# A change to a kernel

A Trainium2 kernel in raw Bass. Each change is traced through the code before it is run; then its result is given, and at the end why.

## The inputs

From the reference program:

~~~python
kernel_name = 'mk_flamingo_gated_d4_seqx_r8_5169d8'
~~~

The reference program's inputs, by name, type and shape:

~~~text
x: float32 [8, 128, 128]
ctx_1024: float32 [8, 128, 128]
g_xattn: float32 [4]
g_ffn: float32 [4]
L0_xattn_Wi_w: float32 [8, 384]
L0_xattn_Wi_b: float32 [8]
L0_xattn_Wf_w: float32 [8, 384]
L0_xattn_Wf_b: float32 [8]
L0_xattn_gn_w: float32 [128]
L0_xattn_gn_b: float32 [128]
L0_ffn_Wg: float32 [128, 8]
L0_ffn_W_in: float32 [8, 128, 512]
L0_ffn_W_out: float32 [8, 256, 128]
L1_xattn_W: float32 [128, 256]
L1_xattn_b: float32 [128]
L1_ffn_w_gate: float32 [384, 128]
L1_ffn_w_up: float32 [384, 128]
L1_ffn_w_down: float32 [128, 384]
L2_xattn_Wk1: float32 [16, 128, 8]
L2_xattn_Wv1: float32 [16, 128, 8]
L2_xattn_Wq1: float32 [16, 128, 8]
L2_xattn_Wo1: float32 [128, 128]
L2_xattn_bo1: float32 [128]
L2_xattn_Wk2: float32 [16, 128, 8]
L2_xattn_Wv2: float32 [16, 128, 8]
L2_xattn_Wq2: float32 [16, 128, 8]
L2_xattn_Wo2: float32 [128, 128]
L2_xattn_bo2: float32 [128]
L2_xattn_Wf: float32 [128, 128]
L2_xattn_bf: float32 [128]
L2_xattn_g1: float32 [128]
L2_xattn_b1: float32 [128]
L2_xattn_g2: float32 [128]
L2_xattn_b2: float32 [128]
L2_xattn_g3: float32 [128]
L2_xattn_b3: float32 [128]
L2_ffn_router_w: float32 [8, 128]
L2_ffn_w13: float32 [8, 128, 512]
L2_ffn_w2: float32 [8, 256, 128]
L3_xattn_Wq: float32 [128, 128]
L3_xattn_bq: float32 [128]
L3_xattn_Wk: float32 [128, 128]
L3_xattn_bk: float32 [128]
L3_xattn_Wv: float32 [128, 128]
L3_xattn_bv: float32 [128]
L3_xattn_Wo: float32 [128, 128]
L3_xattn_bo: float32 [128]
L3_ffn_gate_W: float32 [128, 8]
L3_ffn_W1: float32 [8, 128, 64]
L3_ffn_b1: float32 [8, 64]
L3_ffn_W2: float32 [8, 64, 128]
L3_ffn_b2: float32 [8, 128]
L3_ffn_Ws1: float32 [128, 64]
L3_ffn_bs1: float32 [64]
L3_ffn_Ws2: float32 [64, 128]
L3_ffn_bs2: float32 [128]
L3_ffn_route_scale: float32 []
~~~

## The kernel

This version passes the check below. Parts that the changes do not touch are left out, as marked.

~~~python
from contextlib import ExitStack
import concourse.bass as bass
from concourse import mybir
F32 = mybir.dt.float32
F16 = mybir.dt.float16
BF16 = mybir.dt.bfloat16
I16 = mybir.dt.int16
I32 = mybir.dt.int32
ALU = mybir.AluOpType
ACT = mybir.ActivationFunctionType
AX = mybir.AxisListType
NB = 8
P = 128
D = 128
NE = 8
F = 256
CAP = 320
I1 = 384
H0, D0 = 8, 16
HA, DA = 16, 8
SLOT0, SLOTA = 64, 32
PSUM_BANKS, BANK = 8, 512
MASKED = -1.0e30
MAGIC = 12582912.0
QMAX = 32767.0
QMAX4 = 7.0
FPS = 2
HALF = 4
CUTS = [(0, 512), (512, 1536), (1536, 2560), (2560, 3072)]
NORMS = {"x0_norm": 1e-5, "x0_group": 1e-5, "x1_norm": 1e-5, "x1_out": 1e-5, "f1_down": 1e-5, "a_wo": 1e-6,
         "b_wo": 0.25e-6, "b_f": 1e-6, "b_last": 1e-5, "x3_norm": 1e-5, "c_wo": 1e-5}
EPS = sorted(set(NORMS.values()))
NORM_OF = {"x0_z": "x0_norm", "f0_z": "x0_group", "x1_z": "x1_norm", "f1_z": "x1_out", "x2_z": "f1_down",
           "a_norm": "a_wo", "b_norm": "b_wo", "b_last": "b_f", "f2_z": "b_last", "x3_z": "x3_norm", "f3_z": "c_wo"}
Z_STAGES = ("x0_z", "f0_z", "x1_z", "f1_z", "x2_z", "f2_z", "x3_z", "f3_z")
T_STAGES = tuple(s[:2] + "_t" for s in Z_STAGES)
ATT = ["stack", "max", "again", "exp", "av", "back", "wt"]
CHAINS = {
# ... lines 39 to 61 left out
BATCHES = [(b, b, b // HALF) for b in range(NB)]
EXPERTS = [((e, g), e, g) for g in range(FPS) for e in range(NE)]
HALVES = [(g, 0, g) for g in range(FPS)]
ITEMS = {
# ... lines 66 to 70 left out
PLACE = {
# ... lines 72 to 118 left out
def schedule():
    steps = []
    for phase, names in CHAINS.items():
        items = [item for item, _, _ in ITEMS.get(phase, [(0, 0, 0)])]
        for name in names:
            steps += [(place, name, item) for place, item in zip(PLACE[name], items)]
    return [("setup", 0)] + [(name, item) for _, name, item in sorted(steps, key=lambda step: step[0])]
UNITS = {
# ... lines 127 to 141 left out
def psum_units(stage, item):
    if stage == "x0_gate":
        return ["gates"] if item == 0 else []
    return UNITS.get(stage, [])
WARM = {
# ... lines 147 to 165 left out
class Banks:
    def __init__(self, order, psum, full, free):
        self.psum, self.full, self.free = psum, full, free
        self.place = {}
        n = 0
        for stage, item in order:
            for name in psum_units(stage, item):
                self.place[stage, item, name] = (n % PSUM_BANKS, n // PSUM_BANKS)
                n += 1
    def tile(self, *key):
        k, _ = self.place[key]
        return self.psum[:, k * BANK:(k + 1) * BANK]
    def take(self, pe, *key):
        k, turn = self.place[key]
        if turn:
            pe.wait_ge(self.free[k], turn)
        return self.psum[:, k * BANK:(k + 1) * BANK]
    def freed(self, *key):
        k, turn = self.place[key]
        return self.free[k], turn + 1
    def filled_at(self, *key):
        k, turn = self.place[key]
        return self.full[k], turn + 1
    def fill(self, ins, *key):
        ins.then_inc(self.full[self.place[key][0]], 1)
    def filled(self, eng, *key):
        k, turn = self.place[key]
        eng.wait_ge(self.full[k], turn + 1)
    def emptied(self, eng, *key):
        k, turn = self.place[key]
        eng.wait_ge(self.free[k], turn + 1)
    def get(self, eng, *key):
        self.filled(eng, *key)
        return self.tile(*key)
class Chain:
    def __init__(self, eng, own):
        self.eng, self.own, self.count, self.last = eng, own, {}, None
    def do(self, ins, sem=None):
        sem = self.own if sem is None else sem
        if isinstance(sem, tuple):
            ins.then_inc(sem[0], 1)
            self.last = sem
            return
        ins.then_inc(sem, 1)
        n = self.count[sem.name] = self.count.get(sem.name, 0) + 1
        self.last = (sem, n)
    def sync(self):
        self.eng.wait_ge(*self.last)
def bc(ap, shape):
    return ap.to_broadcast(list(shape))
def gated_stack(nc, t):
    order = schedule()
    with ExitStack() as ctx:
        def sb(name, shape, dt=F32):
            return ctx.enter_context(nc.sbuf_tensor(name, shape, dt))
        sems = {}
        def sem(name):
            if name not in sems:
                sems[name] = ctx.enter_context(nc.semaphore(name))
            return sems[name]
        x = sb("x", [P, NB, D])
        z = sb("z", [P, NB, D])
        zT = sb("zT", [P, NB, P])
        zTh = sb("zTh", [P, NB, P], F16)
        zTl = sb("zTl", [P, NB, P], F16)
        c = sb("c", [P, NB, D])
        cT = sb("cT", [P, NB, P])
        ident = sb("ident", [P, P])
        ident16 = sb("ident16", [P, P], F16)
        identb = sb("identb", [P, P], BF16)
        ones = sb("ones", [P, P])
# ... lines 237 to 247 left out
        split = {"f0": sb("split0", [P, 2 * NE * 2 * F // 2]), "f2": sb("split2", [P, 2 * NE * 2 * F // 2])}
        phase = sb("phase", [P, 8192])
        work = sb("work", [P, 4096])
        win = stage_f32[:, :].rearrange("p (e f) -> p e f", e=NE)
        winh = {k: t_[:, 0:NE * F].bitcast(F16).rearrange("p (e f) -> p e f", e=NE) for k, t_ in split.items()}
        winl = {k: t_[:, NE * F:2 * NE * F].bitcast(F16).rearrange("p (e f) -> p e f", e=NE) for k, t_ in split.items()}
        def carve(region, *tiles):
            at_, out = 0, []
            for shape, dt in tiles:
                n = 1
                for k in shape:
                    n *= k
                words = n if dt == F32 else n // 2
                v_ = region[:, at_:at_ + words]
                if dt != F32:
                    v_ = v_.bitcast(dt)
                names = " ".join("abcd"[:len(shape)])
                if len(shape) > 1:
                    v_ = v_.rearrange(f"p ({names}) -> p {names}", **{"abcd"[i]: shape[i] for i in range(1, len(shape))})
                out.append(v_)
                at_ += words
            assert at_ <= region.shape[1]
            return out
        ctx_kv = stage_f32[:, :].rearrange("p (b l d) -> p b l d", b=NB, l=4)
        wout = sb("wout", [P, NE, 2, D])
        wout16 = sb("wout16", [P, 2, NE, 2, D], F16)
        t1 = sb("t1", [P, NB, D])
        t1f = t1[:, :, :].rearrange("p b d -> p (b d)")
        wif = t1f[0:2 * H0, 0:3 * D]
        late = sb("late", [P, NB * (HA * (DA + 1) + SLOTA - DA - 1)])
        w1 = late[:, 0:2 * D]
        w1T = sb("w1T", [P, 2, D])
        cmean = sb("cmean", [P, NB])
        cmeanB = sb("cmeanB", [P, NB, P])
        at = sb("at", [P, NB, D])
        wq8 = phase[:, 5888:5888 + 9 * D].rearrange("p (i c d) -> p i c d", i=3, c=3)
        w8T = sb("w8T", [P, 3, I1])
        w8s = sb("w8s", [P, 3, 12])
# ... lines 286 to 299 left out
        b32 = sb("b32", [2 * NE, D])
        b16 = sb("b16", [2 * NE, 2, D], F16)
        ws1 = sb("ws1", [P, 64])
        ws2 = sb("ws2", [64, D])
        bs1 = sb("bs1", [64, 1])
        rscale = sb("rscale", [P, 1])
        sel = sb("sel", [2 * NE, 2, 4, P], F16)
        gate16 = sb("gate16", [P, NB, 2, NE], F16)
        bs2 = sb("bs2", [P, 1])
        bs2g = sb("bs2g", [P, 1])
        vecs = ["L0_xattn_gn_w", "L0_xattn_gn_b", "L2_xattn_g2", "L2_xattn_b2", "L2_xattn_g3", "L2_xattn_b3", "L3_xattn_bo"]
        rows = sb("rows", [P, len(vecs), D])
        biases = ["L1_xattn_b", "L2_xattn_bo1", "L2_xattn_bo2", "L2_xattn_bf", "L3_xattn_bq", "L3_xattn_bk", "L3_xattn_bv", "bq2"]
        bias16 = sb("bias16", [P, len(biases), D], F16)
        minus16 = sb("minus16", [P, P], F16)
        g1c = sb("g1c", [P, 1])
        b1c = sb("b1c", [P, 2])
        bias32 = phase[0:2, 8192 - len(biases) * D:8192].rearrange("p (i d) -> p i d", i=len(biases))
        def vec(name):
            return rows[:, vecs.index(name), :]
# ... lines 320 to 322 left out
        rstd = sb("rstd", [P, NB])
        gi = sb("gi", [P, NB, H0])
        gf = sb("gf", [P, NB, H0])
        ga = sb("ga", [P, NB, H0])
        gb = sb("gb", [P, NB, H0])
        cs = sb("cs", [P, NB, H0])
        aT = sb("aT", [NB * H0, P])
        mT = sb("mT", [NB * H0, P])
        mm = sb("mm", [P, NB, H0])
        floor = sb("floor", [P, NB, H0])
        nrm = sb("nrm", [P, 2, H0])
        cm = sb("cm", [P, NB * H0])
        hv = sb("hv", [P, NB, H0])
        hr = sb("hr", [P, NB, H0])
        lg = sb("lg", [P, NB, NE])
        pr = sb("pr", [P, NB, NE])
        p2 = sb("p2", [P, NB, NE])
        eq = sb("eq", [P, NB, NE])
        top = sb("top", [P, NB, 1])
        oh = sb("oh", [P, 2, NB, NE])
        inc = sb("inc", [P, NE, 2, NB])
        gate = sb("gate", [P, NB, NE])
        gsum = sb("gsum", [P, NB, 1])
        mx = sb("mx", [P, 2])
        magic = sb("magic", [P, 1])
        unmagic = sb("unmagic", [P, 1])
        primer = sb("primer", [P, 1])
        gmax = sb("gmax", [P, 2])
        part = sb("part", [P, 2, NB])
        q_cols = ["x", "up", "gate", "prod", "out"]
        q_scale = sb("q_scale", [P, len(q_cols)])
        q_unit = sb("q_unit", [P, len(q_cols)])
        q_step = sb("q_step", [P, len(q_cols)])
        q_inv = sb("q_inv", [P, len(q_cols)])
        q_last = sb("q_last", [P, 1])
        qs = sb("qs", [P, NB, HA, SLOTA], F16)
        ks = sb("ks", [P, NB, HA, SLOTA], F16)
        rden = sb("rden", [P, 2, HA])
        t2 = c
        hh = t1
        acc = at
        mst, am, q0, k0, qk0, avT0, sq = carve(
            phase, ((NB * H0, SLOT0), F16), ((2, 8, P), F16), ((2, H0, SLOT0), F16),
            ((2, H0, SLOT0), F16), ((2, 8, P), F16), ((2, 2, P), F32), ((2, D), F32))
        up, gt, uq_ = carve(phase, ((3, NB * P), F32), ((3, NB * P), F32), ((3 * NB * P,), F16))
        uq = uq_.bitcast(I16)
        xq = c[:, :, :].rearrange("p b d -> p (b d)")
        pT, qkT = carve(phase, ((2, 4, 4, P), F32), ((NB, 8, P), F16))
        act, hidh, hidl = carve(work, ((2, 2, BANK), F32), ((2, 2, BANK), F16), ((2, 2, BANK), F16))
        gq = work[:, 0:1536].bitcast(I16)
        pq = work[:, 1536:3072].bitcast(I16)
        n0 = D0 + 1
        v0, ast = carve(work, ((NB, H0 * n0 + SLOTA - n0), F32), ((NB * H0, SLOT0), F16))
        at_names = ("a_wt", "b_qt", "b_wt", "b_ft", "c_wt")
        sg, *at_tiles = carve(split["f0"], ((3, NB * P), F32), *[((P,), F32)] * len(at_names))
        sgf = sg[:, :, :].rearrange("p c q -> p (c q)")
        sig32 = sgf.bitcast(I32)
        gtf = gt[:, :, :].rearrange("p c q -> p (c q)")
        h3s = [carve(split[f], ((5, BANK), F32))[0] for f in ("f0", "f2")]
        atT = dict(zip(at_names, at_tiles))
        avT, q32 = carve(wout[:, :, :, :].rearrange("p e c d -> p (e c d)"), ((2, 4, P), F32), ((2, 3, D), F32))
        q2T = cmeanB[:, HALF:NB, :].rearrange("p b q -> p (b q)").bitcast(F16).rearrange("p (n j q) -> p n j q", n=2, j=4)
        (vAw,) = carve(late, ((NB, HA * (DA + 1) + SLOTA - DA - 1), F32))
        vA = vAw[:, :, 0:HA * (DA + 1)].rearrange("p b (h d) -> p b h d", h=HA)
        (dec,) = carve(split["f2"], ((4, 4, P), F32))
        dec = dec.rearrange("p (b j) h q -> p b j h q", b=2)
        gT = cmeanB[0:2 * NE, 0:HALF, :].rearrange("p b q -> p (b q)").bitcast(F16).rearrange("p (b q) -> p b q", b=NB)
        q_of = {n: i for i, n in enumerate(q_cols)}
        def col(tile, name, n=1):
            return tile[:, q_of[name]:q_of[name] + n]
        psum = ctx.enter_context(nc.psum_tensor("psum", [P, PSUM_BANKS * BANK], F32))
        full = [sem(f"bank{k}_full") for k in range(PSUM_BANKS)]
        free = [sem(f"bank{k}_free") for k in range(PSUM_BANKS)]
        banks = Banks(order, psum, full, free)
        def turns(*stages):
            return {o: n for n, o in enumerate(o for o in order if o[0] in stages)}
        route_turn = turns("f0_route", "f2_route")
        up_turn = turns("f0_up", "f2_up")
        down_turn = turns("f0_down", "f2_down")
        assert [(s[:2], b) for s, b in up_turn] == [(s[:2], b) for s, b in down_turn]
        norms_ = [o for o in order if o[0] in NORMS]
        norm_turn = {o: n + 1 for n, o in enumerate(norms_)}
        pt_turn = {(s[0], b): n for n, (s, b) in enumerate(o for o in order if o[0] in ("a_exp", "b_exp", "c_exp"))}
        back_users = [(s, b) for s, b in order if s in ("a_back", "b_back", "c_back")]
        back_turn = turns("a_back", "b_back", "c_back")
        pt_users = [(s, b) for s, b in order if s in ("a_av", "b_av", "c_av")]
        assert list(pt_turn) == [(s[0], b) for s, b in pt_users]
        def groups(tile, n):
            return tile.rearrange("p (i g) q -> p g i q", g=n)
        def as16(tile):
            return tile.bitcast(F16)
        done = sem("stored")
        n_loads = {}
        block = ctx.enter_context(nc.Block())
        loads = [
# ... lines 418 to 463 left out
        def loaded(eng, *groups):
            for g in groups:
                eng.wait_ge(sem("loaded_" + g), n_loads[g])
# ... lines 467 to 483 left out
        def _(pool):
            ch = Chain(pool, sem("pool_step"))
            def rsqrt(col, ready):
                pool.wait_ge(*ready)
                ch.do(pool.tensor_tensor(rstd[:, col:col + 1], mv[:, col, 1:2], mhalf[:, 0:1], ALU.pow), sem("rstd_ready"))
            for stage, b in order:
                if stage == "setup":
# ... lines 491 to 499 left out
                    ch.do(pool.memset(maskQ[:, :, :], 0.0))
                    ch.do(pool.memset(v0[:, :, 0:H0 * n0].rearrange("p b (h d) -> p b h d", h=H0)[:, :, :, D0:n0], 1.0))
                    ch.do(pool.memset(v0[:, :, H0 * n0:H0 * n0 + SLOTA - n0], 0.0))
                    ch.sync()
                    ch.do(pool.affine_select(out=tri[:, :], in_=tri[:, :], compare_op=ALU.is_ge, fill=0.0,
# ... lines 505 to 518 left out
                elif stage == "x0_split":
# ... lines 520 to 526 left out
                    if b == 0:
                        pool.wait_ge(sem("cm_ready"), 1)
                    ch.do(pool.tensor_tensor(v0[:, b, 0:H0 * n0].rearrange("p (h d) -> p h d", h=H0)[:, :, 0:D0], cb,
                                             bc(cm[:, b * H0:(b + 1) * H0].unsqueeze(2), [P, H0, D0]), ALU.subtract), sem("v0_ready"))
                    if b == 0:
# ... lines 532 to 608 left out
        def _(pe):
            mm_ = nc.tensor.matmul
            tr = nc.tensor.transpose
            def one(out, a, b_):
                return mm_(out, a, b_, start=True, stop=True)
            def add_bias(out, first, n=1):
                return mm_(out, minus16[:, :], bias16[:, first:first + n, :].rearrange("p i d -> p (i d)"), start=True, stop=False)
            def plus(out, a, b_):
                return mm_(out, a, b_, start=False, stop=True)
            def to_T(key, b):
                pe.wait_ge(sem(key[:2] + "_z"), b + 1)
                u = banks.take(pe, key, b, "u")
                banks.fill(tr(u[:, 0:P], z[:, b, :], ident[:, :]), key, b, "u")
            for stage, b in order:
                if stage == "setup":
# ... lines 624 to 628 left out
                if stage == "setup":
                    loaded(pe, "c")
                    for i in range(2):
                        u = banks.take(pe, "setup", 0, f"ctx{i}")
                        for j in range(4):
                            last = tr(u[:, j * P:(j + 1) * P], c[:, 4 * i + j, :], ident[:, :])
                        banks.fill(last, "setup", 0, f"ctx{i}")
                    loaded(pe, "wif")
                    u = banks.take(pe, "setup", 0, "gate_w")
                    for j in range(3):
                        last = tr(u[:, j * 2 * H0:(j + 1) * 2 * H0], wif[:, j * D:(j + 1) * D], ident[0:2 * H0, 0:2 * H0])
                    banks.fill(last, "setup", 0, "gate_w")
                elif stage == "w1":
                    loaded(pe, "l1")
                    u = banks.take(pe, stage, b, "u")
                    for j in range(2):
                        last = tr(u[:, j * D:(j + 1) * D], w1[:, j * D:(j + 1) * D], ident[:, :])
                    banks.fill(last, stage, b, "u")
                    loaded(pe, "l2")
                    u = banks.take(pe, stage, b, "bq")
                    banks.fill(one(u[0:2, 0:D], b1c[:, :], wB[:, 0, :]), stage, b, "bq")
                elif stage == "w8":
                    pe.wait_ge(sem("w8_ready"), b + 1)
                    u = banks.take(pe, stage, b, "u")
                    for j in range(3):
                        last = tr(u[:, j * P:(j + 1) * P], wq8[:, b, j, :], ident[:, :])
                    banks.fill(last, stage, b, "u")
                elif stage == "router":
                    loaded(pe, "l1")
                    u = banks.take(pe, stage, b, "u")
                    banks.fill(tr(u[:, 0:NE], router[:, :], ident[0:NE, 0:NE]), stage, b, "u")
                elif stage in T_STAGES:
                    to_T(stage, b)
                elif stage == "x0_gate":
                    if b == 0:
                        u0 = banks.take(pe, "x0_gate", 0, "gates")
                        for i in range(2):
                            banks.emptied(pe, "setup", 0, f"ctx{i}")
                        pe.wait_ge(sem("w_kv_ready"), 1)
                    o = u0[:, b * 2 * H0:(b + 1) * 2 * H0]
                    mm_(o, cT[:, b, :], wifT[:, 1, :], start=True, stop=False)
                    banks.emptied(pe, "x0_t", b, "u")
                    last = mm_(o, zT[:, b, :], wifT[:, 0, :], start=False, stop=True)
                    if b == NB - 1:
                        banks.fill(last, "x0_gate", 0, "gates")
                elif stage == "x0_forget":
                    pe.wait_ge(sem("const_ready"), 1)
                    pe.wait_ge(sem("log_forget"), 1)
                    u = banks.take(pe, stage, 0, "csum")
                    banks.fill(one(u[:, 0:NB * H0], tri[:, :], gf[:, :, :]), stage, 0, "csum")
                    banks.emptied(pe, stage, 0, "csum")
                    u = banks.take(pe, stage, 0, "at")
                    banks.fill(tr(u[0:NB * H0, 0:P], ga[:, :, :].rearrange("p b h -> p (b h)"), ident[:, :]), stage, 0, "at")
                    pe.wait_ge(sem("mT_ready"), 1)
                    u = banks.take(pe, stage, 0, "m")
                    banks.fill(tr(u[:, 0:NB * H0], mT[:, :], ident[0:NB * H0, 0:NB * H0]), stage, 0, "m")
                elif stage == "x0_stack":
                    if b == 0:
                        pe.wait_ge(sem("ident16_ready"), 2)
                    pe.wait_ge(sem("q0_ready"), b + 1)
                    pe.wait_ge(sem("k0_ready"), b + 1)
                    u = as16(banks.take(pe, stage, b, "qk"))
                    for i, st in enumerate((q0, k0)):
                        for j in range(4):
                            o = (4 * i + j) * P
                            last = tr(u[:, o:o + P], st[:, b % 2, 2 * j:2 * j + 2, :].rearrange("p h s -> p (h s)"), ident16[:, :])
                    banks.fill(last, stage, b, "qk")
                    u = as16(banks.take(pe, stage, b, "am"))
                    pe.wait_ge(sem("am_ready"), 1)
                    for i, st in enumerate((ast, mst)):
                        for j in range(4):
                            h = b * H0 + 2 * j
                            o = (4 * i + j) * P
                            last = tr(u[:, o:o + P], st[:, h:h + 2, :].rearrange("p h s -> p (h s)"), ident16[:, :])
                    banks.fill(last, stage, b, "am")
                elif stage == "x0_score":
                    if b == 0:
                        pe.wait_ge(sem("ident16_ready"), 2)
                    banks.emptied(pe, "x0_stack", b, "am")
                    us = [banks.take(pe, stage, b, f"e{g}") for g in range(2)]
                    for g in range(2):
                        mm_(us[g], identb[:, :], maskT[:, :, :].rearrange("p h q -> p (h q)"), start=True, stop=False)
                    for j in range(4):
                        for g in range(2):
                            r = 64 * g
                            last = mm_(us[g][:, j * P:(j + 1) * P], am[r:r + 6, b % 2, j, :], am[r:r + 6, b % 2, 4 + j, :],
                                       start=False, stop=(j == 3))
                            if j == 3:
                                banks.fill(last, stage, b, f"e{g}")
                    banks.emptied(pe, "x0_stack", b, "qk")
                    us = [banks.take(pe, stage, b, f"s{g}") for g in range(2)]
                    for j in range(4):
                        for g in range(2):
                            r = 64 * g
                            last = one(us[g][:, j * P:(j + 1) * P], qk0[r:r + 48, b % 2, 4 + j, :], qk0[r:r + 48, b % 2, j, :])
                            if j == 3:
                                banks.fill(last, stage, b, f"s{g}")
                elif stage == "x0_value":
                    pe.wait_ge(sem("v0_ready"), b + 1)
                    u = banks.take(pe, stage, b, "u")
                    for g in range(2):
                        banks.emptied(pe, "x0_score", b, f"s{g}")
                        for j in range(4):
                            h = 2 * j + g
                            last = one(u[32 * j:32 * j + SLOTA, g * P:(g + 1) * P], v0[:, b, h * n0:h * n0 + SLOTA], dec[:, b % 2, g, j, :])
                    banks.fill(last, stage, b, "u")
                elif stage == "x0_back":
                    banks.emptied(pe, "x0_value", b, "u")
                    u = banks.take(pe, stage, b, "u")
                    for g in range(2):
                        last = tr(u[:, g * P:(g + 1) * P], avT0[:, b % 2, g, :], ident[:, :])
                    banks.fill(last, stage, b, "u")
                elif stage in ("f0_route", "f2_route", "f3_route"):
                    w = {"f0_route": wg0, "f2_route": routerT, "f3_route": wg3}[stage]
                    if stage == "f2_route" and b == 0:
                        banks.emptied(pe, "router", 0, "u")
                    if stage == "f3_route":
                        loaded(pe, "l3")
                    own = range(NB) if stage == "f0_route" else range(HALF * b, HALF * (b + 1))
                    u = banks.take(pe, stage, b, "logit")
                    for i, b_ in enumerate(own):
                        banks.emptied(pe, stage[:2] + "_t", b_, "u")
                        last = one(u[:, i * NE:(i + 1) * NE], zT[:, b_, :], w[:, :])
                    banks.fill(last, stage, b, "logit")
                elif stage == "f0_count":
                    pe.wait_ge(sem("oh_ready"), 1)
                    pe.wait_ge(sem("tri_less"), 1)
                    picks = oh[:, :, :, :].rearrange("p k b e -> p e k b")
                    for name, weight in (("total", ones), ("cum", tri)):
                        u = banks.take(pe, stage, 0, name)[:, 0:2 * NB * NE].rearrange("p (e k b) -> p e k b", e=NE, k=2)
                        banks.fill(one(u, weight[:, :], picks), stage, 0, name)
                elif stage == "f3_gt":
                    pe.wait_ge(sem("gate16_ready"), b + 1)
                    u = as16(banks.take(pe, stage, b, "gt"))
                    for j in range(4):
                        last = tr(u[0:2 * NE, j * P:(j + 1) * P], gate16[:, 4 * b + j, :, :].rearrange("p t e -> p (t e)"), ident16[:, :])
                    banks.fill(last, stage, b, "gt")
                elif stage in ("f0_up", "f2_up"):
# ... lines 767 to 773 left out
                    for i, name in enumerate(("a0", "g0", "a1", "g1")):
                        u = banks.take(pe, stage, b, name)
                        f = (i // 2) * P + (i % 2) * F
                        mm_(u, winh[stage[:2]][:, e, f:f + P], xh, start=True, stop=False)
                        mm_(u, winh[stage[:2]][:, e, f:f + P], xl, start=False, stop=False)
                        last = mm_(u, winl[stage[:2]][:, e, f:f + P], xh, start=False, stop=True)
                        banks.fill(last, stage, b, name)
                elif stage in ("f0_down", "f2_down"):
# ... lines 782 to 788 left out
                    for j in range(4):
                        for k in range(2):
                            for i, (h_, w_) in enumerate(((hidh, 0), (hidh, 1), (hidl, 0))):
                                last = mm_(u[:, j * D:(j + 1) * D], h_[:, n % 2, k, j * P:(j + 1) * P], wout16[:, w_, e, k, :],
                                           start=(k == 0 and i == 0), stop=(k == 1 and i == 2))
                    banks.fill(last, stage, b, "u")
                elif stage == "x1_out":
# ... lines 796 to 802 left out
                    add_bias(u[:, 0:D], 0)
                    mm_(u[:, 0:D], zT[:, b, :], w1T[:, 0, :], start=False, stop=False)
                    banks.fill(mm_(u[:, 0:D], cmeanB[:, b, :], w1T[:, 1, :], start=False, stop=True), stage, b, "u")
                elif stage in ("f1_scale", "f1_gate", "f1_prod", "f1_out"):
                    i = ("f1_scale", "f1_gate", "f1_prod", "f1_out").index(stage) + 1
# ... lines 808 to 822 left out
                elif stage == "f1_down":
                    pe.wait_ge(sem("o_odd" if b // 2 % 2 else "o_even"), b // 4 + 1)
                    u = banks.take(pe, stage, b, "u")
                    for k in range(3):
                        last = mm_(u[:, 0:D], sg[:, k, b * P:(b + 1) * P], w8T[:, 2, k * P:(k + 1) * P], start=(k == 0), stop=(k == 2))
                    banks.fill(last, stage, b, "u")
                elif stage == "ctx_kv":
# ... lines 830 to 849 left out
                elif stage in ("b_qt", "b_ft"):
# ... lines 851 to 853 left out
                    u = banks.take(pe, stage, b, "t")
                    banks.fill(tr(u[:, 0:P], t1[:, b, :], ident[:, :]), stage, b, "t")
                elif stage == "b_q":
                    banks.emptied(pe, "b_qt", b, "t")
# ... lines 858 to 860 left out
                elif stage in ("a_stack", "b_stack", "c_stack"):
# ... lines 862 to 865 left out
                    else:
                        banks.emptied(pe, m + "_kv", b, "qkv")
                    u = as16(banks.take(pe, stage, b, "qk"))
                    for i, st in enumerate((qs, ks)):
                        for j in range(4):
                            o = (4 * i + j) * P
                            last = tr(u[:, o:o + P], st[:, b, 4 * j:4 * j + 4, :].rearrange("p h s -> p (h s)"), ident16[:, :])
                    banks.fill(last, stage, b, "qk")
                elif stage in ("a_max", "b_max", "c_max"):
                    m = stage[0]
                    banks.emptied(pe, m + "_stack", b, "qk")
                    for pair in ((0, 1), (2, 3)):
                        us = {i: banks.take(pe, stage, b, f"s{i}") for i in pair}
                        if m == "a":
                            for i in pair:
                                mm_(us[i], identb[:, :], maskQ[:, :, :].rearrange("p h q -> p (h q)"), start=True, stop=False)
                        for j in range(4):
                            for i in pair:
                                r = 32 * i
                                last = mm_(us[i][:, j * P:(j + 1) * P], qkT[r:r + DA, b, j, :], qkT[r:r + DA, b, 4 + j, :],
                                           start=(m != "a"), stop=(j == 3 or m != "a"))
                                if j == 3:
                                    banks.fill(last, stage, b, f"s{i}")
                elif stage in ("a_again", "b_again", "c_again"):
                    m = stage[0]
                    for j in range(4):
                        banks.emptied(pe, m + "_max", b, f"s{j}")
                    u = as16(banks.take(pe, stage, b, "q"))
                    for j in range(4):
                        last = tr(u[:, j * P:(j + 1) * P], qs[:, b, 4 * j:4 * j + 4, :].rearrange("p h s -> p (h s)"), ident16[:, :])
                    banks.fill(last, stage, b, "q")
                elif stage in ("a_exp", "b_exp", "c_exp"):
# ... lines 898 to 900 left out
                    for pair in ((0, 1), (2, 3)):
                        us = {i: banks.take(pe, stage, b, f"t{i}") for i in pair}
                        for j in range(4):
                            for i in pair:
                                r = 32 * i
                                last = one(us[i][:, j * P:(j + 1) * P], qkT[r:r + n, b, 4 + j, :], q2T[r:r + n, pt_turn[m, b] % 2, j, :])
                                if j == 3:
                                    banks.fill(last, stage, b, f"t{i}")
                elif stage in ("a_av", "b_av", "c_av"):
# ... lines 910 to 912 left out
                    for j in range(4):
# ... lines 914 to 917 left out
                        for i in range(4):
                            h = 4 * i + j
                            last = one(u[32 * i:32 * i + SLOTA, j * P:(j + 1) * P], vAw[:, b, h * (DA + 1):h * (DA + 1) + SLOTA], pT[:, n % 2, j, i, :])
                    banks.fill(last, stage, b, "av")
                elif stage in ("a_back", "b_back", "c_back"):
                    pe.wait_ge(*banks.freed(stage[0] + "_av", b, "av"))
                    u = banks.take(pe, stage, b, "back")
                    for j in range(4):
                        last = tr(u[:, j * P:(j + 1) * P], avT[:, pt_turn[stage[0], b] % 2, j, :], ident[:, :])
                    banks.fill(last, stage, b, "back")
                elif stage in ("a_wt", "b_wt", "c_wt"):
                    pe.wait_ge(*banks.freed(stage[0] + "_back", b, "back"))
                    u = banks.take(pe, stage, b, "t")
                    banks.fill(tr(u[:, 0:P], at[:, b, :], ident[:, :]), stage, b, "t")
                elif stage in ("a_wo", "b_wo", "c_wo"):
                    m = stage[0]
# ... lines 934 to 963 left out
                elif stage == "f3_down":
                    pe.wait_ge(sem("b16_ready"), 1)
                    u = banks.take(pe, stage, b, "o")
                    for i in range(2):
                        mm_(u, b16[:, i, :], gT[:, 4 * b:4 * b + 4, :].rearrange("p b q -> p (b q)"), start=(i == 0), stop=False)
                    banks.emptied(pe, "f3_up", b, "h4")
                    mm_(u, ws2[:, :], h3s[b][0:64, 4, :], start=False, stop=False)
                    for k in range(4):
                        banks.emptied(pe, "f3_gate", b, f"gate{k}")
                        last = mm_(u, w32[:, k, :], h3s[b][:, k, :], start=False, stop=(k == 3))
                    banks.fill(last, stage, b, "o")
                elif stage == "f3_back":
                    banks.emptied(pe, "f3_down", b, "o")
                    u = banks.take(pe, stage, b, "back")
                    for j in range(4):
                        last = tr(u[:, j * P:(j + 1) * P], t1[:, 4 * b + j, :], ident[:, :])
                    banks.fill(last, stage, b, "back")
        @block.scalar
        def _(act_):
            ch = Chain(act_, sem("act_step"))
            A = nc.scalar.activation
            def heads(src):
                return src.rearrange("p (h d) -> p h d", h=HA)
            def twice(out, src, signal=None):
                ch.do(A(out, bc(src.unsqueeze(2), [P, HA, 2, DA]), ACT.Copy), signal)
            def copy_free(stage, b, name, out, view, room=None):
                u = banks.get(act_, stage, b, name)
                if room is not None:
                    act_.wait_ge(*room)
                ch.do(A(out, view(u), ACT.Copy), banks.freed(stage, b, name))
            for stage, b in order:
                if stage == "setup":
                    act_.wait_ge(sem("ident_ready"), 1)
                    ch.do(A(ident16[:, :], ident[:, :], ACT.Copy), sem("ident16_ready"))
                    ch.do(A(identb[:, :], ident[:, :], ACT.Copy), sem("ident16_ready"))
                    for i in range(2):
                        copy_free(stage, b, f"ctx{i}", cT[:, 4 * i:4 * i + 4, :], lambda u: u.rearrange("p (b q) -> p b q", b=4))
                    copy_free(stage, b, "gate_w", wifT[:, :, :], lambda u: u[:, 0:6 * H0].rearrange("p (i g) -> p i g", i=3))
                elif stage == "x0_gate" and b == HALF:
                    loaded(act_, "x0")
                    ch.do(A(tg[:, :], tg[:, :], ACT.Tanh), sem("tg_ready"))
                elif stage == "w1":
# ... lines 1006 to 1009 left out
                    ch.do(A(bias16[0:2, :, :], bias32, ACT.Copy), sem("bias_high"))
                    copy_free(stage, b, "u", w1T[:, :, :], lambda u: u[:, 0:2 * D].rearrange("p (i g) -> p i g", i=2))
                elif stage == "w8":
                    copy_free(stage, b, "u", w8T[:, b, :], lambda u: u[:, 0:I1])
                elif stage == "router":
                    copy_free(stage, b, "u", routerT[:, :], lambda u: u[:, 0:NE])
                elif stage in T_STAGES:
                    copy_free(stage, b, "u", zT[:, b, :], lambda u: u[:, 0:P])
                    if stage in ("f0_t", "f2_t"):
                        ch.sync()
                        ch.do(A(zTh[:, b, :], zT[:, b, :], ACT.Copy), sem("zTh_ready"))
                elif stage == "x0_split":
                    if b == 0:
                        loaded(act_, "c")
                        act_.wait_ge(sem("stack_zeros"), 1)
                    cb = c[:, b, :].rearrange("p (h d) -> p h d", h=H0)
                    kk = k0[:, b % 2, :, :]
                    ch.do(A(kk[:, :, 0:D0], cb, ACT.Copy))
                    ch.do(A(kk[:, :, 2 * D0:3 * D0], cb, ACT.Copy), sem("k0_high"))
                elif stage in ("split0", "split2"):
                    f = "f0" if stage == "split0" else "f2"
                    if b == 0:
                        loaded(act_, *(("win", "wout") if f == "f0" else ("win2",)))
                        if f == "f2":
                            banks.filled(act_, "x0_value", NB - 1, "u")
                    if f == "f0":
                        ch.do(A(wout16[:, 0, b, :, :], wout[:, b, :, :], ACT.Copy))
                    ch.do(A(winh[f][:, b, :], win[:, b, :], ACT.Copy), sem("win_high"))
                elif stage == "split_out":
                    if b == 0:
                        loaded(act_, "win2")
                        banks.filled(act_, "f0_down", list(down_turn)[NE * FPS - 1][1], "u")
                    ch.do(A(wout16[:, 0, b, :, :], wout[:, b, :, :], ACT.Copy), sem("wout_high"))
                elif stage in ("f0_cut", "f2_cut"):
                    n = up_turn[stage[:2] + "_up", b]
                    for k in range(2):
                        banks.emptied(act_, stage[:2] + "_up", b, f"g{k}")
                        if n >= 2 and k == 0:
                            banks.filled(act_, *list(down_turn)[n - 2], "u")
                        ch.do(A(hidh[:, n % 2, k, :], act[:, n % 2, k, :], ACT.Copy), sem("hid_high"))
                elif stage == "x0_forget":
                    act_.wait_ge(sem("abs_f"), 1)
                    ch.do(A(ga[:, :, :], ga[:, :, :], ACT.Exp, scale=-1.0))
                    ch.sync()
                    ch.do(A(gb[:, :, :], ga[:, :, :], ACT.Ln, bias=1.0), sem("softplus"))
                    banks.emptied(act_, stage, 0, "m")
                    ch.do(A(floor[:, :, :], gb[:, :, :], ACT.Exp, scale=-1.0), sem("floor_ready"))
                elif stage == "x0_stack":
                    copy_free(stage, b, "qk", qk0[:, b % 2, :, :], lambda u: as16(u).rearrange("p (s q) -> p s q", s=8),
                              banks.filled_at("x0_score", b - 2, "s1") if b >= 2 else None)
                    copy_free(stage, b, "am", am[:, b % 2, :, :], lambda u: as16(u).rearrange("p (s q) -> p s q", s=8))
                elif stage == "x0_score":
                    for j in range(2):
                        u = banks.get(act_, stage, b, f"e{j}")
                        if b >= 2 and j == 0:
                            banks.filled(act_, "x0_value", b - 2, "u")
                        ch.do(A(dec[:, b % 2, j, :, :], u.rearrange("p (h q) -> p h q", h=4), ACT.Exp), banks.freed(stage, b, f"e{j}"))
                elif stage == "x0_value":
                    copy_free(stage, b, "u", avT0[:, b % 2, :, :], lambda u: u[:, 0:2 * P].rearrange("p (g q) -> p g q", g=2),
                              banks.filled_at("x0_back", b - 2, "u") if b >= 2 else None)
                elif stage == "x0_back":
                    u = banks.get(act_, stage, b, "u")[:, 0:2 * P].rearrange("p (g j r) -> p g j r", g=2, j=4)
                    if b >= 2:
                        act_.wait_ge(sem("hv_ready"), b - 1)
                    ch.do(A(sq[:, b % 2, :].rearrange("p (g j d) -> p g j d", g=2, j=4), u[:, :, :, 0:D0], ACT.Square), sem("sq_ready"))
                elif stage in ("f0_route", "f2_route", "f3_route"):
                    bs = slice(0, NB) if stage == "f0_route" else slice(HALF * b, HALF * (b + 1))
                    if stage == "f3_route":
                        u = banks.get(act_, stage, b, "logit")[:, 0:HALF * NE].rearrange("p (b e) -> p b e", b=HALF)
                        ch.do(A(pr[:, bs, :], u, ACT.Exp, scale=-1.0), banks.freed(stage, b, "logit"))
                    else:
                        banks.emptied(act_, stage, b, "logit")
                        ch.do(A(pr[:, bs, :], lg[:, bs, :], ACT.Exp), sem("route_exp"))
                    if stage == "f3_route" and b == 0:
                        loaded(act_, "l3")
                        ch.do(A(b16[:, 0, :], b32[:, :], ACT.Copy), sem("b16_high"))
                elif stage == "f3_gt":
                    copy_free(stage, b, "gt", gT[:, 4 * b:4 * b + 4, :], lambda u: as16(u)[0:2 * NE, 0:BANK].rearrange("p (b q) -> p b q", b=4))
                elif stage in ("f0_up", "f2_up"):
                    e, g = b
                    n = up_turn[stage, b]
                    for k in range(2):
                        u = banks.get(act_, stage, b, f"a{k}")
                        if n >= 2:
                            act_.wait_ge(sem("hid_low"), 2 * (n - 2) + k + 1)
                        ch.do(A(act[:, n % 2, k, :], u, ACT.Gelu if stage == "f0_up" else ACT.Silu),
                              banks.freed(stage, b, f"a{k}"))
                elif stage == "f1_up":
                    cch, g = b
                    for name, dst in (("up", up), ("gate", gt)):
                        copy_free(stage, b, name, dst[:, cch, g * BANK:(g + 1) * BANK], lambda u: u)
                elif stage == "f1_gate":
                    ch.do(A(primer[:, :], magic[:, :], ACT.Sigmoid))
# ... lines 1103 to 1120 left out
                elif stage == "ctx_kv":
                    copy_free(stage, b, "u", ctx_kv[:, b, :, :], lambda u: u.rearrange("p (l d) -> p l d", l=4),
                              (sem("win_split"), NE + b + 1))
                elif stage in ("a_kv", "b_kv", "c_kv"):
# ... lines 1125 to 1144 left out
                elif stage in ("a_stack", "b_stack", "c_stack"):
                    copy_free(stage, b, "qk", qkT[:, b, :, :], lambda u: as16(u).rearrange("p (s q) -> p s q", s=8))
                elif stage in ("a_again", "b_again", "c_again"):
                    n = pt_turn[stage[0], b]
                    copy_free(stage, b, "q", q2T[:, n % 2, :, :], lambda u: as16(u)[:, 0:4 * P].rearrange("p (s q) -> p s q", s=4),
                              banks.filled_at(pt_users[n - 2][0][0] + "_exp", pt_users[n - 2][1], "t3") if n >= 2 else None)
                elif stage in ("a_exp", "b_exp", "c_exp"):
# ... lines 1152 to 1167 left out
                elif stage in atT:
                    copy_free(stage, b, "t", atT[stage][:, :], lambda u: u[:, 0:P])
                elif stage == "f3_up":
                    for k in range(5):
# ... lines 1172 to 1180 left out
        def _(dve):
# ... lines 1182 to 1184 left out
            def free_of(*key):
                return banks.freed(*key)
            def get(stage, b, name):
                return banks.get(dve, stage, b, name)
            def norm_stats(stage, src, b):
                st_ = stats[:, EPS.index(NORMS[stage]), norm_turn[stage, b] % 2, :]
                ch.do(v.bn_stats(st_[:, 0:6], src))
                ch.sync()
                ch.do(v.bn_aggr(mv[:, b, :], st_), sem("stats_ready"))
            def normalise(stage, out, src, b, signal):
                turn = norm_turn[NORM_OF[stage], b]
                dve.wait_ge(sem("rstd_ready"), turn)
                ch.do(ts(out, src, mv[:, b, 0:1], rstd[:, b:b + 1], ALU.subtract, ALU.mult), signal)
            def affine(stage, out, src, b, tmp, gain, plus, signal):
                dve.wait_ge(sem("rstd_ready"), norm_turn[NORM_OF[stage], b])
                ch.do(stt(tmp, src, mv[:, b, 0:1], gain, ALU.subtract, ALU.mult))
                ch.sync()
                ch.do(stt(out, tmp, rstd[:, b:b + 1], plus, ALU.mult, ALU.add), signal)
            def twice(out, src, n):
                ch.do(v.tensor_copy(out, bc(src.unsqueeze(2), [P, n, 2, src.shape[-1]])))
            def low(b, src, i, signal=None):
                st = (qs, ks)[i][:, b, :, :]
                lo = 2 if i == 0 else 1
                ch.do(tt(st[:, :, lo * DA:(lo + 1) * DA], src.rearrange("p (h d) -> p h d", h=HA), st[:, :, 0:DA], ALU.subtract), signal)
            def pick(i, bs, nb):
                ch.sync()
                ch.do(v.tensor_reduce(top[:, bs, 0], eq[:, bs, :], AX.X, ALU.max))
                ch.sync()
                ch.do(tt(oh[:, i, bs, :], eq[:, bs, :], bc(top[:, bs, :], [P, nb, NE]), ALU.is_equal),
                      sem("oh_ready") if i and nb == NB else None)
            def largest(values, bs, nb):
                ch.sync()
                ch.do(v.tensor_reduce(top[:, bs, 0], values, AX.X, ALU.max))
                ch.sync()
                ch.do(tt(eq[:, bs, :], values, bc(top[:, bs, :], [P, nb, NE]), ALU.is_equal))
                ch.sync()
                ch.do(tt(eq[:, bs, :], eq[:, bs, :], rank[:, bs, :], ALU.mult))
            def second(bs, nb):
                ch.sync()
                ch.do(stt(p2[:, bs, :], oh[:, 0, bs, :], -3.0e38, pr[:, bs, :], ALU.mult, ALU.add))
                largest(p2[:, bs, :], bs, nb)
                pick(1, bs, nb)
            def global_max(stage, n):
                u = get(stage, 0, "b")[:, 0:n * P].rearrange("p (c q) -> p c q", c=n)
                ch.do(v.tensor_reduce(gmax[:, 0:n], u, AX.X, ALU.max), free_of(stage, 0, "b"))
                dve.wait_ge(*free_of(stage, 0, "b"))
            def scale_of(name, n, signal):
                s_, un, st_, iv = (col(t_, name, n) for t_ in (q_scale, q_unit, q_step, q_inv))
                ch.do(ts(s_, gmax[:, 0:n], st_[:, 0:1], 1e-12, ALU.mult, ALU.max))
                ch.sync()
                ch.do(v.reciprocal(iv, s_))
                ch.sync()
                ch.do(tt(iv, iv, un, ALU.mult), signal)
                ch.sync()
            def unit_of(name, n):
                ch.do(ts(col(q_step, name, n), col(q_unit, name, n), 1.0 / QMAX, None, ALU.mult))
            for stage, b in order:
                if stage == "setup":
                    ch.do(v.memset(ast.rearrange("p h s -> p (h s)").bitcast(F32), 0.0))
                    ch.do(v.memset(magic[:, :], MAGIC))
                    ch.do(v.memset(unmagic[:, :], -MAGIC))
# ... lines 1246 to 1300 left out
                elif stage == "x0_forget":
# ... lines 1302 to 1317 left out
                    ch.do(v.tensor_copy(aT[:, :], u[0:NB * H0, 0:P]), free_of(stage, 0, "at"))
                    ch.sync()
                    ch.do(v.tensor_tensor_scan(mT[:, :], aT[:, :], aT[:, :], -3.0e38, ALU.max, ALU.max), sem("mT_ready"))
                    def rest(s2, st, o, signal):
                        ch.sync()
                        ch.do(v.tensor_copy(st[:, :, o + 1], s2))
                        ch.sync()
                        ch.do(tt(st[:, :, o + 2], s2, st[:, :, o + 1], ALU.subtract), signal)
# ... lines 1326 to 1349 left out
                elif stage == "x0_back":
                    dve.wait_ge(sem("sq_ready"), b + 1)
                    u = banks.tile(stage, b, "u")[:, 0:2 * P].rearrange("p (g j r) -> p g j r", g=2, j=4)
# ... lines 1353 to 1365 left out
                elif stage == "x0_group":
                    if b == 0:
                        dve.wait_ge(sem("tg_ready"), 1)
                    u = banks.tile("x0_back", b, "u")[:, 0:2 * P].rearrange("p (g j r) -> p g j r", g=2, j=4)
# ... lines 1370 to 1541 left out
                elif stage in ("a_kv", "b_kv", "c_kv"):
# ... lines 1543 to 1546 left out
                    else:
                        u = banks.tile(stage, b, "qkv")
                        low(b, u[:, 0:D], 0)
                        low(b, u[:, D:2 * D] if m == "a" else ctx_kv[:, b, 2, :], 1, free_of(stage, b, "qkv"))
                elif stage == "b_q":
                    dve.wait_ge(sem("b_q_high"), b + 1)
                    low(b, banks.tile(stage, b, "q")[:, 0:D], 0, free_of(stage, b, "q"))
# ... lines 1554 to 1608 left out
_INS = ["x", "ctx_1024", "g_xattn", "g_ffn", "L0_xattn_Wi_w", "L0_xattn_Wi_b", "L0_xattn_Wf_w", "L0_xattn_Wf_b",
# ... lines 1610 to 1617 left out
def kernel(**inputs):
# ... lines 1619 to 1624 left out
    for name in _INS:
# ... lines 1626 to 1629 left out
        tensors[name] = nc.dram_tensor(f"in_{name}", a.shape, _mybir.dt.from_np(a.dtype), kind="ExternalInput").ap()
    tensors["out"] = nc.dram_tensor("out", (8, 128, 128), _mybir.dt.float32, kind="ExternalOutput").ap()
# ... lines 1632 to 1635 left out
~~~

## The check

Each version is built for the chip and then run in the instruction-level simulator with its race detector on. The run must end, and the outputs must be finite and agree with the reference within bounds. A version can fail by a data race, a semaphore race, a deadlock, NaN or inf, wrong values, a read of memory that it has not written, or a refusal by the build. The simulator fills memory that was never written with NaN and refuses most reads of bytes that still belong to an earlier tile. The race detector takes semaphore waits and drains, with what follows from them, as order. Queue order serves between TensorE's matmuls and transposes, except in the row-tile case below; on another engine it does not order a compute instruction's write after an earlier compute instruction's read, whatever the distance. It also counts as data races, when nothing orders them, two engines on one PSUM bank and 32-partition quadrant, reads included; two matmuls from different row tiles of one tiling mode into one bank and quadrant; and two Pool instructions in which different Q7 cores both read or both write the same 16 partitions, the cores being counted from each operand's start partition. A wait on an engine's compute instruction covers its earlier compute instructions. Most reads of SBUF or PSUM bytes last written under another tensor's name are refused, padding included.

## Change 1, to the kernel above

~~~diff
--- before.py
+++ after.py
@@ -362,7 +362,7 @@
         hh = t1
         acc = at
         mst, am, q0, k0, qk0, avT0, sq = carve(
-            phase, ((NB * H0, SLOT0), F16), ((2, 8, P), F16), ((2, H0, SLOT0), F16),
+            phase, ((NB * H0, SLOTA), F16), ((2, 4, P), F16), ((2, H0, SLOT0), F16),
             ((2, H0, SLOT0), F16), ((2, 8, P), F16), ((2, 2, P), F32), ((2, D), F32))
         up, gt, uq_ = carve(phase, ((3, NB * P), F32), ((3, NB * P), F32), ((3 * NB * P,), F16))
         uq = uq_.bitcast(I16)
@@ -372,7 +372,7 @@
         gq = work[:, 0:1536].bitcast(I16)
         pq = work[:, 1536:3072].bitcast(I16)
         n0 = D0 + 1
-        v0, ast = carve(work, ((NB, H0 * n0 + SLOTA - n0), F32), ((NB * H0, SLOT0), F16))
+        v0, ast = carve(work, ((NB, H0 * n0 + SLOTA - n0), F32), ((NB * H0, SLOTA), F16))
         at_names = ("a_wt", "b_qt", "b_wt", "b_ft", "c_wt")
         sg, *at_tiles = carve(split["f0"], ((3, NB * P), F32), *[((P,), F32)] * len(at_names))
         sgf = sg[:, :, :].rearrange("p c q -> p (c q)")
@@ -696,10 +696,10 @@
                     u = as16(banks.take(pe, stage, b, "am"))
                     pe.wait_ge(sem("am_ready"), 1)
                     for i, st in enumerate((ast, mst)):
-                        for j in range(4):
-                            h = b * H0 + 2 * j
-                            o = (4 * i + j) * P
-                            last = tr(u[:, o:o + P], st[:, h:h + 2, :].rearrange("p h s -> p (h s)"), ident16[:, :])
+                        for j in range(2):
+                            h = b * H0 + 4 * j
+                            o = (2 * i + j) * P
+                            last = tr(u[:, o:o + P], st[:, h:h + 4, :].rearrange("p h s -> p (h s)"), ident16[:, :])
                     banks.fill(last, stage, b, "am")
                 elif stage == "x0_score":
                     if b == 0:
@@ -708,11 +708,15 @@
                     us = [banks.take(pe, stage, b, f"e{g}") for g in range(2)]
                     for g in range(2):
                         mm_(us[g], identb[:, :], maskT[:, :, :].rearrange("p h q -> p (h q)"), start=True, stop=False)
-                    for j in range(4):
+                    for j in (0, 2, 1, 3):
+                        if j == 1:
+                            pe.wait_ge(sem("am_half"), 2 * (b + 1))
                         for g in range(2):
-                            r = 64 * g
-                            last = mm_(us[g][:, j * P:(j + 1) * P], am[r:r + 6, b % 2, j, :], am[r:r + 6, b % 2, 4 + j, :],
+                            r = 64 * (j % 2) + 32 * g
+                            last = mm_(us[g][:, j * P:(j + 1) * P], am[r:r + 6, b % 2, j // 2, :], am[r:r + 6, b % 2, 2 + j // 2, :],
                                        start=False, stop=(j == 3))
+                            if j == 2:
+                                last.then_inc(sem("am_half"), 1)
                             if j == 3:
                                 banks.fill(last, stage, b, f"e{g}")
                     banks.emptied(pe, "x0_stack", b, "qk")
@@ -1057,7 +1061,7 @@
                 elif stage == "x0_stack":
                     copy_free(stage, b, "qk", qk0[:, b % 2, :, :], lambda u: as16(u).rearrange("p (s q) -> p s q", s=8),
                               banks.filled_at("x0_score", b - 2, "s1") if b >= 2 else None)
-                    copy_free(stage, b, "am", am[:, b % 2, :, :], lambda u: as16(u).rearrange("p (s q) -> p s q", s=8))
+                    copy_free(stage, b, "am", am[:, b % 2, :, :], lambda u: as16(u)[:, 0:4 * P].rearrange("p (s q) -> p s q", s=4))
                 elif stage == "x0_score":
                     for j in range(2):
                         u = banks.get(act_, stage, b, f"e{j}")
~~~

### Trace

1. The diff, hunk by hunk.
 - `phase` carve: `mst` goes from 64 to 32 slots per head and `am` from 8 to 4 blocks, so the tiles behind them move down.
 - `work` carve: `ast` goes from 64 to 32 slots.
 - PE `x0_stack`: four transposes in place of eight, four heads each, into `u` columns 0 to 511 (fp16).
 - PE `x0_score`: j order (0, 2, 1, 3), a new semaphore `am_half`, new rows `r` and new block indices of `am`.
 - ACT `x0_stack`: the `am` copy takes 4*P columns.

2. Carve of `phase`, in fp32 words.
 - Before: `mst` 2048, `am` 1024, `q0` 512, `k0` 512, `qk0` 1024, `avT0` 512, `sq` 256, ending at 5888, where `wq8` starts.
 - After: `mst` 0-1024, `am` 1024-1536, `q0` to 2048, `k0` to 2560, `qk0` to 3584, `avT0` to 4096, `sq` to 4352.
 - Every tile stays below 5888, so `wq8` (5888-7040) and `bias32` (7168-8192) stay clear.

3. Do the moved tiles meet `up` (0-3072), `gt` (3072-6144) or `pT`/`qkT` without order?
 - Those views already lay over the x0 tiles. `up` and `gt` are written by ACT `copy_free` after a `f1_up` bank is full, and the a/b/c tiles later still.
 - The PE fill for `f1_up` comes behind the PE's own x0 transposes and score matmuls. It also depends on the DVE results of x0_group, f0 and x1, which come after the DVE's reads of `q0` and `sq`.
 - Moving a tile inside 0-5888 changes which later view covers it, not that chain.

4. Carve of `work`. `v0` takes 8*(8*17+32-17) = 8*151 = 1208 words; `ast` now 1208-2232, before to 3256.
 - The new range lies inside the old one, so `act`, `hidh` and `gq` meet no new bytes.
 - The clear is `v.memset(ast.rearrange("p h s -> p (h s)").bitcast(F32), 0.0)`, 2048 fp16 or 1024 fp32: it follows the shape and covers all 32 slots.

5. Who writes `mst` before the transposes? Its clear and the main slot writes are in lines left out. The printed `rest` writes `st[:, :, o + 1]` and `st[:, :, o + 2]`, which index by slot. The score uses six slots, and six fit in 32. No printed line gives a fixed width of 64 for `mst` or `ast`.

6. PE `x0_stack`, b=0: i=0 (`ast`), j=0: heads 0-3, columns 0-127; j=1: heads 4-7, 128-255. i=1 (`mst`): 256-383 and 384-511. At b=7, j=1: h=56+4=60, heads 60-63, the last of 64.
 - `st[:, h:h + 4, :]` is 4*32 = 128 columns, so each transpose fills 128 partitions. Rows are 128 fp16 starting on a 4-byte boundary, which meets the pairing rule the Trainium skill gives for 2-byte transposes in "PSUM — Partial Sum Buffer".
 - ACT reads exactly `as16(u)[:, 0:4 * P]`, the 512 written, into `am[:, b % 2, :, :]` of shape 4 x P. Nothing unwritten is read.

7. Head mapping. Head of (j, g) is 2j+g, as before. Its block is (2j+g)//4 = j//2; its place in the block is 2*(j%2)+g, so the row is 64*(j%2)+32g, the code's `r`.
 - j=0, g=1: head 1, block 0, row 32. j=1, g=0: head 2, block 0, row 64. j=2, g=0: head 4, block 1, row 0. j=3, g=1: head 7, block 1, row 96.
 - The `mst` operand is block 2+j//2, matching i=1 at offset 2. Output column j and bank g are unchanged, so `dec` and `x0_value` keep their meaning.
 - Both operands start at the same row, one of 0/32/64/96, with K=6. These are legal row tile starts.

8. Two row tiles now write one bank: e0 gets row 0 (j=0, 2) and row 64 (j=1, 3); e1 gets row 32 and row 96. Can they overlap? The Trainium skill's "PSUM — Partial Sum Buffer" says different row tiles must not write one bank and quadrant together.
 - Between them stands `pe.wait_ge(sem("am_half"), 2 * (b + 1))`, and both j=2 matmuls do `last.then_inc(sem("am_half"), 1)`.
 - b=0: g=0 and g=1 bring the count to 2, and the wait asks 2. b=3: from 6 to 8, wait 8. b=7: 16, wait 16.
 - The increments sit on the matmuls, so they mark completion. Both banks' last first-half matmuls are counted, and each covers the j=0 ones before it.
 - Inside one half, e0 and e1 are different banks. j=0 and j=2 share a row tile per bank, as do j=1 and j=3, and TensorE queue order serves there.

9. Can `am_half` deadlock or be met by other increments? The j=2 matmuls stand before the wait in the same queue and need nothing later. Batch b+1's increments come behind batch b's wait. All increments come from PE in order, so the value at each wait has one meaning. No instruction gets two increments: j=2 gets `am_half`, j=3 gets `fill`.

10. Accumulation. The mask matmul with K=128, `start=True`, covers all 512 columns and sets the bits; each head matmul with `start=False` adds to 128 columns. Reordering j touches disjoint columns. `stop=(j == 3)` is still on the last matmul of each bank. The mask is a full-array matmul, so it is not a row tile of the 32-row mode. The s0/s1 matmuls go to other banks.

11. Reuse of `am[:, b % 2]` at b=2: ACT's preceding `qk` copy waits on `banks.filled_at("x0_score", b - 2, "s1")`, and that fill is on a PE matmul issued after all e matmuls of b-2. A wait on it covers those reads. The `am` copy comes behind that wait on ACT. PE's `banks.emptied(pe, "x0_stack", b, "am")` precedes the reads in the other direction.

12. Weighing. The riskiest new access is the j=1 matmul from row 64 into the bank row 0 was writing; the `am_half` wait closes it with the right count for every b. Layout, head mapping, initialisation of `ast` and extents agree. What remains is the unseen `mst` set-up, which nothing printed makes suspect. The forecast is that the version passes.

Verdict before the run: it passes the check (chance of passing: 88 in 100).

### Result

The version passed the check. It also gave the right result on a Trainium2 chip.

## Why change 1 passed

A near version failed with a data race:

~~~text
PsumBankConflict: PSUM bank conflict (core 0): PE WRITE(psum) and the earlier PE WRITE(psum) both use PSUM bank 3, partitions 0-31, and nothing orders them: the earlier instruction is PE instruction #102 and engine PE is only synchronized with PE instructions through #87. PSUM collision: two Tensor Engine matmuls from different row tiles (stationary operands at SBUF partitions 0 and 64, tiling mode 32x128) write the same PSUM bank quadrant (partitions 0-127 and 0-127) without ordering. The PE array runs different row tiles of one tiling mode concurrently; on trn2 this is NRT error 1004 (PSUM_COLLISION) at 4 or more fp32 columns per matmul and silently wrong sums at 1-2 columns.
[cut]
~~~

From that version to this one:

~~~diff
--- before.py
+++ after.py
@@ -709,9 +709,13 @@
                     for g in range(2):
                         mm_(us[g], identb[:, :], maskT[:, :, :].rearrange("p h q -> p (h q)"), start=True, stop=False)
-                    for j in range(4):
+                    for j in (0, 2, 1, 3):
+                        if j == 1:
+                            pe.wait_ge(sem("am_half"), 2 * (b + 1))
                         for g in range(2):
                             r = 64 * (j % 2) + 32 * g
                             last = mm_(us[g][:, j * P:(j + 1) * P], am[r:r + 6, b % 2, j // 2, :], am[r:r + 6, b % 2, 2 + j // 2, :],
                                        start=False, stop=(j == 3))
+                            if j == 2:
+                                last.then_inc(sem("am_half"), 1)
                             if j == 3:
                                 banks.fill(last, stage, b, f"e{g}")
~~~

Packing four heads per 128-column block puts heads at rows 0, 32, 64 and 96. In bank e0 the j = 0 and 2 matmuls read `am` from row 0 and the j = 1 and 3 matmuls from row 64; in e1 the rows are 32 and 96. One PSUM bank is therefore written by two row tiles, which queue order does not separate. The PSUM page says that different row tiles may not write one bank and quadrant together, and the message says the same.

The change groups the loop as `for j in (0, 2, 1, 3)` and puts `pe.wait_ge(sem("am_half"), 2 * (b + 1))` before j = 1. Each j = 2 matmul carries `last.then_inc(sem("am_half"), 1)`, so the wait covers the first-half writes to both banks. One crossing per batch is enough, because within each half a bank sees a single row tile.

The near version had the same packed `am` and the same `r`, but ran `range(4)` with no wait. Its j = 1 matmul followed j = 0 into the same bank with no wait between. The message names stationary operands at partitions 0 and 64 on bank 3, with PE synchronized only through #87 against #102. That is likely the e0 pair j = 0 and j = 1.

The trace in hindsight. The forecast was right. Step 8 decided it: row 0 against row 64 in one bank, closed by the `am_half` wait, with counts 2, 8 and 16 for b = 0, 3 and 7 correct on recount. The near version's message confirms that hazard. Steps 3 and 5 rested partly on left-out lines: the full order of the later `phase` users, and the clear and main slot writes of `mst`. The passing run settles both for the checker, and the correct chip result agrees.

To carry over. When a repacking moves matmul operands to new start partitions, list the row tiles that write each PSUM bank. Where two of one tiling mode differ in one quadrant of the bank, look for a wait on the earlier tile's completed matmuls, or an explicit drain, before the first matmul of the other, since TensorE queue order does not serve across row tiles of one tiling mode.
